# A change to a kernel

A Trainium2 kernel in raw Bass. Each change is traced through the code before it is run; then its result is given, and at the end why.

## The inputs

The reference program's inputs, by name, type and shape:

~~~text
L0_attn_x: float32 [2, 1024, 512]
L0_attn_Wq: float32 [512, 512]
L0_attn_bq: float32 [512]
L0_attn_Wk: float32 [512, 512]
L0_attn_bk: float32 [512]
L0_attn_Wv: float32 [512, 512]
L0_attn_bv: float32 [512]
L0_attn_Wg: float32 [512, 512]
L0_attn_bg: float32 [512]
L0_attn_Wo: float32 [512, 512]
L0_attn_bo: float32 [512]
L0_ffn_Wr: float32 [512, 32]
L0_ffn_Wg: float32 [32, 512, 352]
L0_ffn_Wu: float32 [32, 512, 352]
L0_ffn_Wd: float32 [32, 352, 512]
L0_ffn_Wsg: float32 [512, 1408]
L0_ffn_Wsu: float32 [512, 1408]
L0_ffn_Wsd: float32 [1408, 512]
L0_ffn_Wse: float32 [512, 1]
L0_c: float32 [2, 512]
L0_wmod: float32 [512, 3072]
~~~

## The kernel

This version passes the check below. Parts that the changes do not touch are left out, as marked.

~~~python
import concourse.bass as bass
from concourse import mybir
from contextlib import ExitStack
F32 = mybir.dt.float32
F32R = mybir.dt.float32r
BF16 = mybir.dt.bfloat16
F16 = mybir.dt.float16
I32 = mybir.dt.int32
U32 = mybir.dt.uint32
ALU = mybir.AluOpType
ACT = mybir.ActivationFunctionType
P = 128
B, T, D = 2, 1024, 512
H, DK = 16, 32
CS = 64
KC = D // P
TPB = T // P
NT = B * TPB
HG = P // DK
NG = H // HG
SW = P + HG
LN_EPS = 1e-5
DEN_EPS = 1e-6
E, TOPK, CAP = 32, 4, 64
RW = E + 2
F, FS = 352, 1408
def raw(ap):
    return ap.bitcast(F32)
# ... lines 29 to 34 left out
def wait_tile(eng, sem, j, b, d=0, per=1, k=None):
# ... lines 36 to 50 left out
def attention(nc, io, scr):
    with ExitStack() as ctx:
        def sb(name, shape, dt=F32):
            return ctx.enter_context(nc.sbuf_tensor(name, shape, dt))
# ... lines 55 to 68 left out
        NSTAGE = 3
# ... lines 70 to 81 left out
        hT = [sb(f"hT{i}", [P, 2, KC, P], F32R) for i in range(2)]
# ... lines 83 to 102 left out
        bank = [ctx.enter_context(nc.psum_tensor(f"bank{i}", [P, D], F32)) for i in range(4)]
        psS = ctx.enter_context(nc.psum_tensor("psS", [P, 2, 512], F32))
        psN = ctx.enter_context(nc.psum_tensor("psN", [P, 2, 512], F32))
        waited_pool, waited_dve, waited_sp = (io[f"waited_{e}"] for e in ("pool", "dve", "sp"))
# ... lines 107 to 153 left out
        with nc.Block() as block:
# ... lines 155 to 270 left out
                        pool.tensor_tensor(h2[bl], h2[bl], mod["sb"][:, bl, :], ALU.add).then_inc(h2_done, 1)
# ... lines 272 to 500 left out
            def _(pe):
# ... lines 502 to 529 left out
                def step(j, b):
# ... lines 531 to 538 left out
                    if real(j, b, 1):
# ... lines 540 to 542 left out
                        for c in range(2):
                            wait_tile(pe, state_done, j, b, 1, 2, c)
                            rows = slice(c * CS, (c + 1) * CS)
                            for g in range(NG):
                                last = nc.tensor.matmul(psS[:, g // 2, (g % 2) * SW:(g % 2 + 1) * SW],
# ... lines 548 to 567 left out
                    if real(j, b, 1):
# ... lines 569 to 571 left out
                        for g in range(NG):
                            last = nc.tensor.transpose(bank[3][:, g * P:(g + 1) * P], feat[bl][:, g * P:(g + 1) * P],
# ... lines 574 to 587 left out
                    if real(j, b, 1):
# ... lines 589 to 592 left out
                        for c in range(2):
                            wait_tile(pe, blocks_done, j, b, 1, 2, c + 1)
                            for g in range(NG):
                                last = nc.tensor.matmul(psN[c * CS:(c + 1) * CS, g // 2, (g % 2) * SW:(g % 2 + 1) * SW],
                                                        qT[:, g, c * CS:(c + 1) * CS], blocks[c][:, g, :],
                                                        start=True, stop=True)
                        last.then_inc(n_mm, 1)
                run_steps(pe, step)
FCH = FS // P
GROUP = 3
NGROUPS = -(-FCH // GROUP)
SUB = 4
UNITS = NT // SUB
XPU = 4
FIRST_X = 2
LAST_X = FIRST_X + E // XPU
TABLE_COLS = 8 + E + 2 * NT + P
FX = -(-F // P)
RAW_SLOTS = 4
S1 = CAP // 8
def chunks_of(g):
    return GROUP if g < NGROUPS - 1 else FCH - GROUP * (NGROUPS - 1)
def chunk_no(u, c, last):
# ... lines 616 to 666 stand in the diff
            return ctx.enter_context(nc.sbuf_tensor(name, shape, dt))
        def sem(name):
            return ctx.enter_context(nc.semaphore(name))
        logits, ident = io["logits"], io["ident"]
        FD = GROUP * D
        x2s = sb("x2s", [P, NT, D])
        gb = sb("gb", [P, B, D])
        ws = [sb(f"ws{c}", [P, 2, 3 * D], F32R) for c in range(GROUP)]
        ws_raw = sb("ws_raw", [P, 3 * D])
        hT = sb("h2T_unit", [P, SUB, 2, KC, P], F32R)
        guT = [sb(f"guT{c}", [P, 2, SUB * P], F32R) for c in range(GROUP)]
        sil = sb("sil", [P, SUB * P])
        gu = sb("gu", [P, SUB * P])
        dn_tmp = [sb(f"dn_tmp{i}", [P, D]) for i in range(2)]
        sig4 = sb("sig4", [P, SUB])
        wx_raw = sb("wx_raw", [P, RAW_SLOTS, FX * D])
        wx = [sb(f"wx_{n}", [P, 2, FX * D], F32R) for n in ("gate", "up", "down")]
        rows = [sb(f"rows{i}", [P, D]) for i in range(2)]
        xs = [sb(f"xs{i}", [P, 2, KC, P], F32R) for i in range(2)]
        low_g, low_u = sb("low_g", [CAP, F]), sb("low_u", [CAP, F])
        xg, xu = sb("xg", [CAP, F]), sb("xu", [CAP, F])
        xgu = sb("xgu", [CAP, FX * P])
        xguT = sb("xguT", [P, FX, P], F32R)
        low_y = sb("low_y", [CAP, D])
        ye = sb("ye", [CAP, D])
        sig = sb("sig", [P, NT])
# ... lines 693 to 699 stand in the diff
        used = [0]
        def take(n):
            used[0] += n
            return free[:, used[0] - n:used[0]]
        def by_tile(ap, n=E):
            return ap.rearrange("p (t e) -> p t e", e=n)
        PE_ = NT * E
        prob = by_tile(take(PE_))
        one_hot_flat, picked_flat = take(TOPK * PE_), take(TOPK * PE_)
        one_hot = one_hot_flat.rearrange("p (t k e) -> p t k e", k=TOPK, e=E)
        picked = picked_flat.rearrange("p (t k e) -> p t k e", k=TOPK, e=E)
# ... lines 711 to 714 left out
        before = take(P // 2).bitcast(BF16)
# ... lines 716 to 730 left out
        inv_i = sb("inv_i", [P, 2, 8], I32)
        bankA = [ctx.enter_context(nc.psum_tensor(f"bankA{i}", [P, D], F32)) for i in range(2)]
        bankB = [ctx.enter_context(nc.psum_tensor(f"bankB{i}", [P, D], F32)) for i in range(2)]
        psXG = ctx.enter_context(nc.psum_tensor("psXG", [P, D], F32))
        psXU = ctx.enter_context(nc.psum_tensor("psXU", [P, D], F32))
        psT = ctx.enter_context(nc.psum_tensor("psT", [P, D], F32))
# ... lines 737 to 739 left out
        x2_in, gb_in, table_in, hT_in = sem("x2_in"), sem("gb_in"), sem("table_in"), sem("hT_in")
        wgu_in, wgu_hi, wgu_lo = sem("wgu_in"), sem("wgu_hi"), sem("wgu_lo")
        wdn_in, wdn_hi, wdn_lo = sem("wdn_in"), sem("wdn_hi"), sem("wdn_lo")
        gate_mm, up_mm, sil_done, gu_done = sem("gate_mm"), sem("up_mm"), sem("sil_done"), sem("gu_done")
        gu_hi, gu_lo = sem("gu_hi"), sem("gu_lo")
        dn_mm, dn_evac, dn_added, sig4_done = sem("dn_mm"), sem("dn_evac"), sem("dn_added"), sem("sig4_done")
        wx_in = [sem(f"wx_in{i}") for i in range(RAW_SLOTS)]
        wxg_hi, wxd_hi = sem("wxg_hi"), sem("wxd_hi")
        wxg_lo, wxd_lo = sem("wxg_lo"), sem("wxd_lo")
# ... lines 749 to 753 left out
        xd_mm, y_low, ye_add, ye_out = sem("xd_mm"), sem("y_low"), sem("ye_add"), sem("ye_out")
        slot_copied, w_copied = sem("slot_copied"), sem("w_copied")
        y_in = [[sem(f"y_in{i}{k}") for k in range(TOPK)] for i in range(2)]
        cm_step, cm_done, cb_added = sem("cm_step"), sem("cm_done"), sem("cb_added")
        r_chain, r_exp, r_pe, r_consts = sem("r_chain"), sem("r_exp"), sem("r_pe"), sem("r_consts")
        r_dve, tok_moved, out_done = sem("r_dve"), sem("tok_moved"), sem("out_done")
        waited_pool, waited_pe = io["waited_pool"], io["waited_pe"]
        ye_rows = scr["ye"].rearrange("e c d -> (e c) d")
        h2_rows = scr["h2"].rearrange("b j p d -> (b j p) d")
        h2T_tiles = scr["h2T"].rearrange("b j p n -> p (b j) n")
# ... lines 764 to 766 left out
        cm = [free[:, (8 + i) * D:(9 + i) * D] for i in range(2)]
        gu_w, down_w = slice(0, 2 * D), slice(2 * D, 3 * D)
        def raw_value(m, x):
            per_unit = 64
            return per_unit * x + sum(32 if k % 3 == 2 else 16 for k in range(m % RAW_SLOTS, m + 1, RAW_SLOTS))
        def tile_no(kind, s, r):
            return 4 * (s - 2) + r if kind == "combine4" else 2 * UNITS + 2 * s + r
        def tile_uses(kind, s, r):
            return 2 * (s - 2) + r // 2 + 1 if kind == "combine4" else UNITS + s + 1
        def tile_batch(kind, s, r):
            return 0 if kind == "combine4" else 1
        with nc.Block() as block:
            @block.sync
            def _(sp):
                sp.dma_start(tables[:], io["tables"]).then_inc(table_in, 16)
                def load_gu(n):
                    if n:
                        sp.wait_ge(wgu_lo, n)
                    sp.dma_start(ws_raw[:, gu_w], io["ws"][n][:, gu_w]).then_inc(wgu_in, 16)
                def load_down(n):
                    if n:
                        sp.wait_ge(wdn_lo, n)
                    sp.dma_start(ws_raw[:, down_w], io["ws"][n][:, down_w]).then_inc(wdn_in, 16)
                load_gu(0)
                sp.dma_start(raw(hT[:].rearrange("p i s c t -> p i (s c t)")), h2T_tiles[:, 0:SUB, :]).then_inc(hT_in, 16)
                load_down(0)
                for n in range(1, GROUP):
                    load_gu(n)
# ... lines 795 to 851 stand in the diff
                pool.memset(xgu[:, F:FX * P], 0.0).then_inc(r_consts, 1)
                pool.memset(ones, 1.0).then_inc(r_consts, 1)
                pool.wait_ge(x2_in, 16)
                def unit(g, s, kind, order):
# ... lines 856 to 862 stand in the diff
                                pool.tensor_copy(tok_now[:], tok_of_slot[:, bass.ds(x * 2, 2)]).then_inc(tok_copied, 1)
                                pool.wait_ge(tok_copied, x + 1)
                                pool.sem_inc(waited_pool, 1)
# ... lines 866 to 871 stand in the diff
                            if r == 0 and not (isinstance(u, int) and u == 0):
                                pool.wait_ge(dn_added, SUB * u)
                            if r == 0 and kind == "combine4":
                                pool.wait_ge(cb_added, tile_no(kind, s, 2) + 1)
                            if r == 0 and kind == "combine2":
                                pool.wait_ge(cb_added, tile_no(kind, s, 1) + 1)
                            pool.tensor_tensor(x2s[:, i], x2s[:, i], dn_tmp[r % 2][:], ALU.add).then_inc(dn_added, 1)
                        elif what == "fetch":
                            i = tile_no(kind, s, r)
                            if r == 0:
# ... lines 882 to 906 stand in the diff
                def split_down_w(n, c):
                    act.wait_ge(wdn_in, 16 * (n + 1))
                    nc.scalar.copy(ws[c][:, 0, down_w], ws_raw[:, down_w]).then_inc(wdn_hi, 1)
                for n in range(GROUP):
                    split_gu_w(n, n)
                    split_down_w(n, n)
                def unit(g, s, kind, order):
                    u, x = UNITS * g + s, UNITS * g + s - FIRST_X
                    e0 = x * XPU
                    for what, r in order:
                        q, e = chunk_no(u, r, g == NGROUPS - 1), e0 + r
                        if what == "gate":
                            act.wait_ge(gate_mm, q + 1)
                            if not (isinstance(q, int) and q == 0):
                                act.wait_ge(gu_done, q)
                            nc.scalar.activation(sil[:], pair[r][0][:], ACT.Silu).then_inc(sil_done, 1)
                        elif what == "up":
                            act.wait_ge(gu_done, q + 1)
                            if not (isinstance(u, int) and u == 0):
                                act.wait_ge(dn_mm, SUB * u)
                            nc.scalar.copy(guT[r][:, 0], gu[:]).then_inc(gu_hi, 1)
                        elif what == "new_gu":
                            act.wait_ge(up_mm, q + 1)
                            split_gu_w(GROUP * (g + 1) + r, r)
                        elif what == "new_down":
                            act.wait_ge(dn_mm, SUB * u)
                            split_down_w(GROUP * g + r, r)
                        elif what == "route" and r == 0:
# ... lines 935 to 946 stand in the diff
                            act.wait_ge(wx_in[slot], raw_value(3 * r + 2, x))
                            nc.scalar.copy(wx[2][:, 0], wx_raw[:, slot]).then_inc(wxd_hi, 1)
                        elif what == "rows":
                            act.wait_ge(rows_mm, 1 + 2 * x + r + 1)
# ... lines 951 to 961 stand in the diff
                            act.wait_ge(mid_mm, 1 + e + 1)
                            act.wait_ge(xd_mm, 1 + e)
                            nc.scalar.copy(xguT[:, :, 0:CAP], psT[:, 0:FX * CAP].rearrange("p (c m) -> p c m", c=FX))\
                                .then_inc(mid_hi, 1)
                        elif what == "exp_down":
# ... lines 967 to 975 stand in the diff
                               (ye_add, 1), (cm_done, 2)):
                    dve.sem_inc(s_, v_)
                links = [0]
                def link(ins):
                    links[0] += 1
                    ins.then_inc(r_chain, 1)
                    dve.wait_ge(r_chain, links[0])
                def split_gu_w(n, c):
                    dve.wait_ge(wgu_hi, n + 1)
                    nc.vector.tensor_tensor(ws[c][:, 1, gu_w], ws_raw[:, gu_w], raw(ws[c][:, 0, gu_w]), ALU.subtract)\
                        .then_inc(wgu_lo, 1)
                def split_down_w(n, c):
                    dve.wait_ge(wdn_hi, n + 1)
                    nc.vector.tensor_tensor(ws[c][:, 1, down_w], ws_raw[:, down_w], raw(ws[c][:, 0, down_w]), ALU.subtract)\
# ... lines 990 to 993 left out
                def route(r):
                    v = nc.vector
                    if r == 0:
# ... lines 997 to 999 left out
                        v.tensor_tensor(prob, logits[:, :, 0:E], small[:, 0].unsqueeze(2).broadcast_to((P, NT, E)),
                                        ALU.subtract).then_inc(r_dve, 1)
# ... lines 1002 to 1005 left out
                        for t in range(NT):
                            last = v.max(top[:, t], prob[:, t])
                        link(last)
                        for t in range(NT):
                            last = v.max_index(top_i[:, t], top[:, t], prob[:, t])
# ... lines 1011 to 1041 left out
                    elif r == 3:
# ... lines 1043 to 1047 left out
                        v.tensor_tensor(digit0, digit0, token_id.unsqueeze(2).broadcast_to((P, NT, E * S1)), ALU.mult)\
                            .then_inc(r_dve, 1)
                    else:
                        dve.wait_ge(r_pe, 2)
                        for h in range(2):
                            src = (psXG if h == 0 else psXU)[:, 0:P].rearrange("p (e c) -> p c e", c=S1)
                            link(v.tensor_tensor(inv[:, h], src, own_half.unsqueeze(1).broadcast_to((P, S1, NT)), ALU.mult))
                        link(v.tensor_reduce(inv_f[:], inv[:], axis=mybir.AxisListType.X, op=ALU.add))
                        v.tensor_copy(inv_i[:], inv_f[:]).then_inc(r_dve, 1)
                def unit(g, s, kind, order):
                    u, x = UNITS * g + s, UNITS * g + s - FIRST_X
# ... lines 1059 to 1071 stand in the diff
                            split_gu_w(GROUP * (g + 1) + r, r)
                        elif what == "new_down":
                            split_down_w(GROUP * g + r, r)
                        elif what == "down":
                            if r == 0:
                                dve.wait_ge(r_exp, 2)
                                if g == 0 and isinstance(s, int) and s == 0:
                                    dve.wait_ge(gb_in, 16)
                                else:
                                    dve.wait_ge(dn_evac, SUB * u)
                                nc.vector.tensor_copy(sig4[:], sig[:, bass.ds(s * SUB, SUB)]).then_inc(sig4_done, 1)
                                dve.wait_ge(sig4_done, u + 1)
                            dve.wait_ge(dn_mm, SUB * u + r + 1)
                            if not (isinstance(u, int) and u == 0 and r < 2):
                                dve.wait_ge(dn_added, SUB * u + r - 1)
                            nc.vector.scalar_tensor_tensor(dn_tmp[r % 2][:], down_bank[r][:], sig4[:, r:r + 1],
# ... lines 1088 to 1098 stand in the diff
                                                    ALU.subtract).then_inc(wxd_lo, 1)
                        elif what == "rows":
                            dve.wait_ge(rows_hi, 2 * x + r + 1)
# ... lines 1102 to 1112 stand in the diff
                            nc.vector.tensor_tensor(xgu[:, 0:F], xg[:], xu[:], ALU.mult).then_inc(xgu_done, 1)
                        elif what == "mid":
                            dve.wait_ge(mid_hi, e + 1)
                            nc.vector.tensor_tensor(xguT[:, :, CAP:P], psT[:, 0:FX * CAP].rearrange("p (c m) -> p c m", c=FX),
# ... lines 1117 to 1123 stand in the diff
                            nc.vector.tensor_copy(w_now[:], w_top[:, i, :]).then_inc(w_copied, 1)
                            dve.wait_ge(w_copied, i + 1)
                            dve.wait_ge(y_in[r % 2][0], 16 * tile_uses(kind, s, r))
                            if r >= 2:
                                dve.wait_ge(cb_added, i - 1)
                            nc.vector.tensor_scalar(cm[r % 2], y_buf[r % 2][0], w_now[:, 0:1], None, ALU.mult)\
                                .then_inc(cm_step, 1)
                            for k in range(1, TOPK):
                                dve.wait_ge(cm_step, TOPK * i + k)
                                dve.wait_ge(y_in[r % 2][k], 16 * tile_uses(kind, s, r))
                                nc.vector.scalar_tensor_tensor(cm[r % 2], y_buf[r % 2][k], w_now[:, k:k + 1], cm[r % 2],
                                                               ALU.mult, ALU.add).then_inc(cm_step, 1)
# ... lines 1136 to 1142 stand in the diff
                    pe.sem_inc(s_, 1)
                def product(out_, pairs):
                    passes = [(l[i], r[k]) for l, r in pairs for i, k in ((0, 0), (0, 1), (1, 0))]
                    for n, (l, r) in enumerate(passes):
                        last = nc.tensor.matmul(out_, l, r, start=n == 0, stop=n == len(passes) - 1)
                    return last
                def halves(ap, cols):
                    return ap[:, 0, cols], ap[:, 1, cols]
                def in_unit(part, c):
                    return hT[:, :, part, c, :]
                def unit(g, s, kind, order):
                    u, x = UNITS * g + s, UNITS * g + s - FIRST_X
                    e0, nch = x * XPU, chunks_of(g)
                    first = isinstance(u, int) and u == 0
                    for what, r in order:
                        q, e = chunk_no(u, r, g == NGROUPS - 1), e0 + r
                        if what in ("gate", "up"):
                            which = 0 if what == "gate" else 1
                            if what == "gate":
                                pe.wait_ge(wgu_lo, GROUP * g + r + 1)
                                if r == 0:
                                    pe.wait_ge(hT_in, 16 * (u + 1))
                            if r == 0 and not first:
                                pe.wait_ge(dn_evac, SUB * u - 1 + which)
# ... lines 1167 to 1178 left out
                        elif what == "route" and r == 1:
# ... lines 1180 to 1182 left out
                            for t in range(NT - 1):
                                left = NT - 1 - t
                                last = nc.tensor.matmul(psXG[:, (t + 1) * E:NT * E], ones,
# ... lines 1186 to 1188 left out
                        elif what == "route" and r == 3:
                            pe.wait_ge(r_dve, 3)
                            for h, ps in ((0, psXG), (1, psXU)):
                                for t in range(NT):
                                    last = nc.tensor.matmul(ps[:, 0:P], digit1[:, t, h * P:(h + 1) * P],
                                                            digit0[:, t, h * P:(h + 1) * P], start=t == 0, stop=t == NT - 1)
                            last.then_inc(r_pe, 1)
                        elif what == "rows":
# ... lines 1197 to 1199 left out
                            for c in range(KC):
                                last = nc.tensor.transpose(psT[:, c * P:(c + 1) * P], v[:, c, :], ident[:])
                            last.then_inc(rows_mm, 1)
                        elif what == "gu":
                            pe.wait_ge(rows_lo, 1 + 2 * x + r // 2 + 1)
                            pe.wait_ge(wxg_lo, 2 + 2 * (e + 1))
                            pe.wait_ge(xadd, 1 + e)
                            for c in range(KC):
                                for ps, w in ((psXG, wx[0]), (psXU, wx[1])):
                                    for part in range(2):
                                        last = nc.tensor.matmul(ps[:, 0:F], xs[r // 2][:, r % 2, c, :],
                                                                w[:, part, c * F:(c + 1) * F],
                                                                start=c == 0 and part == 0, stop=c == KC - 1 and part == 1)
                            last.then_inc(xgu_mm, 1)
                        elif what == "mid":
# ... lines 1215 to 1219 left out
                            pe.sem_inc(waited_pe, 1)
                            for c in range(FX):
                                last = nc.tensor.transpose(psT[:, c * CAP:(c + 1) * CAP], xgu[:, c * P:(c + 1) * P],
                                                           ident[0:CAP, 0:CAP])
                            last.then_inc(mid_mm, 1)
                        elif what == "exp_down":
                            pe.wait_ge(mid_lo, 1 + e + 1)
                            pe.wait_ge(wxd_lo, 2 + e + 1)
                            pe.wait_ge(ye_add, 1 + e)
                            for c in range(FX):
                                k = min(P, F - c * P)
                                for part in range(2):
# ... lines 1232 to 1238 stand in the diff
        "slots": nc.dram_tensor("slots_scratch", (E * CAP,), I32).ap(),
        "gb": nc.dram_tensor("gb_scratch", (P, B, D), F32).ap(),
        "x2": nc.dram_tensor("x2_scratch", (B, TPB, P, D), F32).ap(),
        "h2": nc.dram_tensor("h2_scratch", (B, TPB, P, D), F32).ap(),
        "h2T": nc.dram_tensor("h2T_scratch", (B, TPB, P, 2 * D), F32).ap(),
    }
    with ExitStack() as ctx:
        both = {**ins, "logits": ctx.enter_context(nc.sbuf_tensor("logits", [P, NT, RW], F32)),
                "ident": ctx.enter_context(nc.sbuf_tensor("ident", [P, P], F32))}
        for e in ("pool", "dve", "sp", "pe"):
            both[f"waited_{e}"] = ctx.enter_context(nc.semaphore(f"waited_{e}"))
        attention(nc, both, scr)
        ffn(nc, both, scr, out)
_OUTS = [((B, T, D), "float32")]
def _layout(inputs):
# ... lines 1254 to 1262 left out
    rows, cols = np.arange(P)[:, None] // DK, np.concatenate([np.arange(P) // DK, np.arange(HG)])[None]
# ... lines 1264 to 1297 left out
~~~

## The check

Each version is built for the chip and then run in the instruction-level simulator with its race detector on. The run must end, and the outputs must be finite and agree with the reference within bounds. A version can fail by a data race, a semaphore race, a deadlock, NaN or inf, wrong values, a read of memory that it has not written, or a refusal by the build. The simulator fills memory that was never written with NaN and refuses most reads of bytes that still belong to an earlier tile. The race detector takes semaphore waits and drains, with what follows from them, as order. Queue order serves between TensorE's matmuls and transposes, except in the row-tile case below; on another engine it does not order a compute instruction's write after an earlier compute instruction's read, whatever the distance. It also counts as data races, when nothing orders them, two engines on one PSUM bank and 32-partition quadrant, reads included; two matmuls from different row tiles of one tiling mode into one bank and quadrant; and two Pool instructions in which different Q7 cores both read or both write the same 16 partitions, the cores being counted from each operand's start partition. A wait on an engine's compute instruction covers its earlier compute instructions. Most reads of SBUF or PSUM bytes last written under another tensor's name are refused, padding included.

## Change 1, to the kernel above

~~~diff
--- before.py
+++ after.py
@@ -616,51 +616,91 @@
     if last:
         return GROUP * UNITS * (NGROUPS - 1) + chunks_of(NGROUPS - 1) * (u - UNITS * (NGROUPS - 1)) + c
     return GROUP * u + c
-ROUTING0 = [("gate", 0), ("up", 0), ("route", 0), ("gate", 1), ("up", 1), ("route", 1), ("gate", 2), ("up", 2),
-            ("route", 2), ("down", 0), ("down", 1), ("down", 2), ("down", 3)]
-ROUTING1 = [("gate", 0), ("route", 3), ("up", 0), ("route", 4), ("gate", 1), ("up", 1), ("gate", 2), ("up", 2),
-            ("down", 0), ("down", 1), ("down", 2), ("down", 3)]
-WITH_X = [("gather", 0), ("gather", 1), ("split_gu", 0), ("gate", 0), ("rows", 0), ("up", 0), ("split_d", 0),
-          ("gu", 0), ("split_gu", 1), ("gate", 1), ("mid", 0), ("up", 1), ("gu", 1), ("split_gu", 2),
-          ("exp_down", 0), ("split_d", 1), ("gate", 2), ("mid", 1), ("rows", 1), ("up", 2), ("gu", 2),
-          ("split_gu", 3), ("exp_down", 1), ("split_d", 2), ("down", 0), ("mid", 2), ("down", 1), ("gu", 3),
-          ("exp_down", 2), ("split_d", 3), ("down", 2), ("mid", 3), ("down", 3), ("exp_down", 3)]
-COMBINE4 = [("fetch", 0), ("gate", 0), ("up", 0), ("fetch", 1), ("combine", 0), ("gate", 1), ("up", 1), ("fetch", 2),
-            ("combine", 1), ("gate", 2), ("up", 2), ("fetch", 3), ("combine", 2), ("down", 0), ("down", 1),
-            ("down", 2), ("down", 3), ("combine", 3)]
-COMBINE2 = [("fetch", 0), ("gate", 0), ("up", 0), ("fetch", 1), ("combine", 0), ("gate", 1), ("up", 1),
-            ("combine", 1), ("down", 0), ("down", 1), ("down", 2), ("down", 3), ("store", 0)]
+def per_engine(order):
+    fine = []
+    for what, r in order:
+        fine += [("mult", r), ("gu_lo", r)] if what == "up" else [(what, r)]
+    return {"pe": order, "act": order, "pool": order, "dve": fine, "sp": [x for x in order if x[0] == "route"] + [("hT", 0)]}
+ROUTING0 = per_engine([("gate", 0), ("up", 0), ("route", 0), ("gate", 1), ("up", 1), ("route", 1), ("gate", 2),
+                       ("up", 2), ("route", 2), ("down", 0), ("down", 1), ("down", 2), ("down", 3)])
+ROUTING1 = per_engine([("gate", 0), ("route", 3), ("up", 0), ("route", 4), ("gate", 1), ("up", 1), ("gate", 2),
+                       ("up", 2), ("down", 0), ("down", 1), ("down", 2), ("down", 3)])
+for engine, items in (("sp", [("weights", 4)]), ("pool", [("gather", 0), ("gather", 1)]),
+                      ("act", [("split_g", 4), ("split_u", 4), ("split_d", 4)]),
+                      ("dve", [("split_g", 4), ("split_u", 4), ("split_d", 4)])):
+    ROUTING1[engine] = ROUTING1[engine] + items
+WITH_X = {
+    "pe": [("rows", 0), ("gate", 0), ("gu", 0), ("up", 0), ("mid", 0), ("gate", 1), ("exp_down", 0), ("gu", 1),
+           ("up", 1), ("mid", 1), ("gate", 2), ("rows", 1), ("exp_down", 1), ("gu", 2), ("up", 2), ("mid", 2),
+           ("exp_down", 2), ("down", 0), ("gu", 3), ("down", 1), ("down", 2), ("mid", 3), ("down", 3), ("exp_down", 3)],
+    "act": [("rows", 0), ("gate", 0), ("low", 0), ("split_g", 1), ("silu", 0), ("split_u", 1), ("up", 0), ("mid", 0),
+            ("gate", 1), ("exp_down", 0), ("split_d", 1), ("low", 1), ("split_g", 2), ("silu", 1), ("split_u", 2),
+            ("up", 1), ("mid", 1), ("gate", 2), ("rows", 1), ("exp_down", 1), ("split_d", 2), ("low", 2),
+            ("split_g", 3), ("silu", 2), ("split_u", 3), ("up", 2), ("mid", 2), ("exp_down", 2), ("split_d", 3),
+            ("low", 3), ("split_g", 4), ("silu", 3), ("split_u", 4), ("mid", 3), ("exp_down", 3), ("split_d", 4)],
+    "dve": [("rows", 0), ("sum", 0), ("xmul", 0), ("mult", 0), ("split_g", 1), ("mid", 0), ("gu_lo", 0), ("split_u", 1),
+            ("exp_down", 0), ("split_d", 1), ("sum", 1), ("xmul", 1), ("mult", 1), ("split_g", 2), ("mid", 1),
+            ("gu_lo", 1), ("split_u", 2), ("rows", 1), ("exp_down", 1), ("split_d", 2), ("sum", 2), ("xmul", 2),
+            ("mult", 2), ("split_g", 3), ("mid", 2), ("gu_lo", 2), ("split_u", 3), ("exp_down", 2), ("down", 0),
+            ("split_d", 3), ("sum", 3), ("xmul", 3), ("down", 1), ("split_g", 4), ("down", 2), ("mid", 3),
+            ("split_u", 4), ("down", 3), ("exp_down", 3), ("split_d", 4)],
+    "pool": [("ye_out", 0), ("ye_out", 1), ("gather", 0), ("gather", 1), ("ye_out", 2), ("down", 0), ("down", 1),
+             ("down", 2), ("down", 3), ("ye_out", 3)],
+    "sp": [("weights", 1), ("weights", 2), ("weights", 3), ("hT", 0), ("weights", 4)],
+}
+COMBINE4 = per_engine([("fetch", 0), ("gate", 0), ("up", 0), ("fetch", 1), ("combine", 0), ("gate", 1), ("up", 1),
+                       ("fetch", 2), ("combine", 1), ("gate", 2), ("up", 2), ("fetch", 3), ("combine", 2), ("down", 0),
+                       ("down", 1), ("down", 2), ("down", 3), ("combine", 3)])
+COMBINE2 = per_engine([("fetch", 0), ("gate", 0), ("up", 0), ("fetch", 1), ("combine", 0), ("gate", 1), ("up", 1),
+                       ("combine", 1), ("down", 0), ("down", 1), ("down", 2), ("down", 3)])
+def last_experts(order):
+    return {e: [x for x in items if x[0] != "gather" and x[1] != 4] for e, items in order.items()}
+def stores(order, *back):
+    first, last = [("store", n) for n in back if n], [("store", n) for n in back if not n]
+    return {**order, "sp": first + [x for x in order["sp"] if last == [] or x[0] != "hT"] + last}
+def insert(items, at, after):
+    out = []
+    for x in items:
+        new = at.get(x, [])
+        out += [x] + new if after else new + [x]
+    return out
 def with_next_group(order, chunks):
-    out = []
-    for item in order:
-        out.append(item)
-        if item[0] == "up" and item[1] < chunks:
-            out.append(("new_gu", item[1]))
-    return out
+    gu = [("new_gu", c) for c in range(chunks)]
+    sp = order["sp"]
+    if ("weights", 1) in sp:
+        sp = insert(sp, {("weights", c + 1): [gu[c]] for c in range(chunks)}, False)
+    else:
+        sp = gu + sp
+    return {**order, "act": insert(order["act"], {("up", c): [gu[c]] for c in range(chunks)}, True),
+            "dve": insert(order["dve"], {("gu_lo", c): [gu[c]] for c in range(chunks)}, True),
+            "sp": insert(sp, {("hT", 0): [("next_down", 0)]}, True)}
 def with_new_down(order, chunks):
-    out, before = [], {("up", 0): 0, ("gate", 1): 1, ("up", 1): 2}
-    for item in order:
-        if before.get(item, chunks) < chunks:
-            out.append(("new_down", before[item]))
-        out.append(item)
-    return out
-def run_units(eng, unit):
-    unit(0, 0, "routing0", ROUTING0)
-    unit(0, 1, "routing1", ROUTING1)
-    unit(0, 2, "experts", WITH_X)
-    unit(0, 3, "experts", with_next_group(WITH_X, chunks_of(1)))
-    unit(1, 0, "experts", with_new_down(WITH_X, chunks_of(1)))
+    new = [("new_down", c) for c in range(chunks)]
+    later = lambda name: {(name, c - 1): [new[c]] for c in range(1, chunks)}
+    sp = order["sp"]
+    sp = insert(sp, {("weights", c): [new[c]] for c in range(1, chunks)}, True) \
+        if ("weights", 1) in sp else new[1:] + sp
+    return {**order, "act": insert(insert(order["act"], {("up", 0): [new[0]]}, False), later("up"), True),
+            "dve": insert(insert(order["dve"], {("mult", 0): [new[0]]}, False), later("gu_lo"), True), "sp": sp}
+def run_units(eng, name, unit):
+    def run(g, s, kind, order):
+        unit(g, s, kind, order[name])
+    run(0, 0, "routing0", ROUTING0)
+    run(0, 1, "routing1", ROUTING1)
+    run(0, 2, "experts", WITH_X)
+    run(0, 3, "experts", with_next_group(WITH_X, chunks_of(1)))
+    run(1, 0, "experts", with_new_down(WITH_X, chunks_of(1)))
     with eng.Fori(1, 3) as s:
-        unit(1, s, "experts", WITH_X)
-    unit(1, 3, "experts", with_next_group(WITH_X, chunks_of(2)))
-    unit(2, 0, "experts", with_new_down(WITH_X, chunks_of(2)))
-    unit(2, 1, "experts", WITH_X)
-    unit(2, 2, "combine4", COMBINE4)
-    unit(2, 3, "combine4", with_next_group(COMBINE4, chunks_of(3)))
-    unit(3, 0, "combine2", with_new_down(COMBINE2, chunks_of(3)))
+        run(1, s, "experts", WITH_X)
+    run(1, 3, "experts", with_next_group(WITH_X, chunks_of(2)))
+    run(2, 0, "experts", with_new_down(WITH_X, chunks_of(2)))
+    run(2, 1, "experts", last_experts(WITH_X))
+    run(2, 2, "combine4", COMBINE4)
+    run(2, 3, "combine4", with_next_group(COMBINE4, chunks_of(3)))
+    run(3, 0, "combine2", with_new_down(COMBINE2, chunks_of(3)))
     with eng.Fori(1, 3) as s:
-        unit(3, s, "combine2", COMBINE2)
-    unit(3, 3, "combine2", COMBINE2)
+        run(3, s, "combine2", stores(COMBINE2, 1))
+    run(3, 3, "combine2", stores(COMBINE2, 1, 0))
 def ffn(nc, io, scr, out):
     with ExitStack() as ctx:
         def sb(name, shape, dt=F32):
@@ -693,7 +733,7 @@
         w_top = sb("w_top", [P, NT, TOPK])
         slot_top = sb("slot_top", [P, NT, TOPK], I32)
         w_now = sb("w_now", [P, TOPK])
-        slot_now = sb("slot_now", [P, TOPK], I32)
+        slot_now = [sb(f"slot_now{i}", [P, TOPK], I32) for i in range(2)]
         tok_of_slot = sb("tok_of_slot", [P, E // 2], I32)
         tok_now = sb("tok_now", [P, 2], I32)
         free = wx_raw[:].rearrange("p s n -> p (s n)")
@@ -795,57 +835,57 @@
                     load_down(n)
                 sp.dma_start(gb[:], scr["gb"]).then_inc(gb_in, 16)
                 sp.dma_start(x2s[:], x2_tiles).then_inc(x2_in, 16)
+                def load_expert(x, r):
+                    for m in range(3 * r, 3 * r + 3):
+                        e, slot = x * XPU + r, m % RAW_SLOTS
+                        old_e, old = x * XPU + (m - RAW_SLOTS) // 3, (m - RAW_SLOTS) % 3
+                        if not (isinstance(old_e, int) and old_e < 0):
+                            if old == 2:
+                                sp.wait_ge(wxd_lo, 2 + old_e + 1)
+                            else:
+                                sp.wait_ge(wxg_lo, 2 + 2 * old_e + old + 1)
+                        if m % 3 < 2:
+                            w = io["wg_x"] if m % 3 == 0 else io["wu_x"]
+                            sp.dma_start(wx_raw[:, slot, 0:KC * F], w[e].rearrange("(p c) f -> p (c f)", c=KC))\
+                              .then_inc(wx_in[slot], 16)
+                        else:
+                            w, full = io["wd_x"][e], F // P
+                            sp.dma_start(wx_raw[:, slot, 0:full * D].rearrange("p (c n) -> p c n", n=D),
+                                         w[0:full * P].rearrange("(c p) n -> p c n", p=P)).then_inc(wx_in[slot], 16)
+                            sp.dma_start(wx_raw[0:F - full * P, slot, full * D:FX * D], w[full * P:F])\
+                              .then_inc(wx_in[slot], 16)
                 def unit(g, s, kind, order):
                     u = UNITS * g + s
-                    if not (isinstance(u, int) and u == 0):
-                        sp.wait_ge(up_mm, chunk_no(u, 0, g == NGROUPS - 1))
-                        sp.dma_start(raw(hT[:].rearrange("p i s c t -> p i (s c t)")), h2T_tiles[:, bass.ds(s * SUB, SUB), :])\
-                          .then_inc(hT_in, 16)
-                    if kind == "routing1":
-                        sp.wait_ge(r_dve, 4)
-                        sp.dma_start(scr["slots"].rearrange("(h p c) -> p h c", h=2, p=P), inv_i[:]).then_inc(tok_moved, 16)
-                        sp.wait_ge(tok_moved, 16)
-                        with nc.allow_non_contiguous_dma("2048 slot numbers, once"):
-                            sp.dma_start(tok_of_slot[:], scr["slots"].rearrange("(n p) -> p n", p=P)).then_inc(tok_moved, 16)
-                        sp.wait_ge(tok_moved, 32)
-                    weights = [(what, GROUP * (g + 1) + c if what == "new_gu" else GROUP * g + c)
-                               for what, c in order if what in ("new_gu", "new_down")]
-                    if ("new_gu", GROUP * (g + 1)) in weights:
-                        weights.append(("new_down", GROUP * (g + 1)))
-                    elif ("new_down", GROUP * g) in weights:
-                        weights.remove(("new_down", GROUP * g))
-                    def load(what, n):
-                        (load_gu if what == "new_gu" else load_down)(n)
-                    if kind == "experts":
-                        x = u - FIRST_X
-                        for m in range(3 * XPU):
-                            if m % 3 == 0 and weights and (m or weights[0][0] == "new_gu"):
-                                load(*weights.pop(0))
-                            e, slot = x * XPU + m // 3, m % RAW_SLOTS
-                            old = m - RAW_SLOTS
-                            old_e = x * XPU + old // 3
-                            if old % 3 == 2:
-                                sp.wait_ge(wxd_lo, 2 + old_e + 1)
-                            else:
-                                sp.wait_ge(wxg_lo, 2 + 2 * old_e + old % 3 + 1)
-                            if m % 3 < 2:
-                                w = io["wg_x"] if m % 3 == 0 else io["wu_x"]
-                                sp.dma_start(wx_raw[:, slot, 0:KC * F], w[e].rearrange("(p c) f -> p (c f)", c=KC))\
-                                  .then_inc(wx_in[slot], 16)
-                            else:
-                                w, full = io["wd_x"][e], F // P
-                                sp.dma_start(wx_raw[:, slot, 0:full * D].rearrange("p (c n) -> p c n", n=D),
-                                             w[0:full * P].rearrange("(c p) n -> p c n", p=P)).then_inc(wx_in[slot], 16)
-                                sp.dma_start(wx_raw[0:F - full * P, slot, full * D:FX * D], w[full * P:F])\
-                                  .then_inc(wx_in[slot], 16)
-                    while weights:
-                        load(*weights.pop(0))
-                    if kind == "combine2":
-                        for t in ([] if isinstance(s, int) and s == 0 else [s - 1]) + ([s] if isinstance(s, int) and s == 3 else []):
+                    x = u - FIRST_X
+                    for what, r in order:
+                        if what == "route" and r == 4:
+                            sp.wait_ge(r_dve, 4)
+                            sp.dma_start(scr["slots"].rearrange("(h p c) -> p h c", h=2, p=P), inv_i[:])\
+                              .then_inc(tok_moved, 16)
+                            sp.wait_ge(tok_moved, 16)
+                            with nc.allow_non_contiguous_dma("2048 slot numbers, once"):
+                                sp.dma_start(tok_of_slot[:], scr["slots"].rearrange("(n p) -> p n", p=P))\
+                                  .then_inc(tok_moved, 16)
+                            sp.wait_ge(tok_moved, 32)
+                        elif what == "weights":
+                            load_expert(x, r)
+                        elif what == "hT":
+                            sp.wait_ge(up_mm, chunk_no(u, chunks_of(g), g == NGROUPS - 1))
+                            nxt = (s + 1) % UNITS if isinstance(s, int) else s + 1
+                            sp.dma_start(raw(hT[:].rearrange("p i s c t -> p i (s c t)")),
+                                         h2T_tiles[:, bass.ds(nxt * SUB, SUB), :]).then_inc(hT_in, 16)
+                        elif what == "new_gu":
+                            load_gu(GROUP * (g + 1) + r)
+                        elif what == "next_down":
+                            load_down(GROUP * (g + 1))
+                        elif what == "new_down":
+                            load_down(GROUP * g + r)
+                        elif what == "store":
+                            t = s - r
                             sp.wait_ge(dn_added, SUB * (UNITS * g + t + 1))
                             sp.dma_start(out_tiles[:, bass.ds(t * SUB, SUB), :], x2s[:, bass.ds(t * SUB, SUB), :])\
                               .then_inc(out_done, 16)
-                run_units(sp, unit)
+                run_units(sp, "sp", unit)
                 sp.wait_ge(out_done, 16 * UNITS)
             @block.gpsimd
             def _(pool):
@@ -856,7 +896,7 @@
                     u = UNITS * g + s
                     for what, r in order:
                         if what == "gather":
-                            x = u - FIRST_X
+                            x = u - FIRST_X + 1
                             if r == 0:
                                 pool.wait_ge(rows_mm, 1 + 2 * x)
                                 pool.wait_ge(tok_moved, 32)
@@ -866,6 +906,11 @@
                             pool.indirect_dma_start(rows[r][:], None, h2_rows,
                                                     bass.IndirectOffsetOnAxis(tok_now[:, r:r + 1], 0))\
                                 .then_inc(rows_in[r], 16)
+                        elif what == "ye_out":
+                            e = (u - FIRST_X) * XPU + r
+                            pool.wait_ge(ye_add, 1 + e + 1)
+                            pool.sem_inc(waited_pool, 1)
+                            pool.dma_start(scr["ye"][e], ye[:]).then_inc(ye_out, 16)
                         elif what == "down":
                             i = s * SUB + r
                             pool.wait_ge(dn_evac, SUB * u + r + 1)
@@ -882,25 +927,17 @@
                                 pool.wait_ge(wxg_lo, 2 + 2 * E)
                                 pool.wait_ge(wxd_lo, 2 + E)
                             pool.wait_ge(cm_done, i + 1)
-                            if r:
-                                pool.wait_ge(y_in[1 - r % 2][TOPK - 1], 16 * tile_uses(kind, s, r - 1))
-                            pool.tensor_copy(slot_now[:], slot_top[:, i, :]).then_inc(slot_copied, 1)
-                            pool.wait_ge(ye_out, 16 * (E + 1))
+                            pool.tensor_copy(slot_now[r % 2][:], slot_top[:, i, :]).then_inc(slot_copied, 1)
+                            pool.wait_ge(ye_out, 16 * E)
                             pool.wait_ge(slot_copied, i + 1)
                             pool.sem_inc(waited_pool, 1)
                             for k in range(TOPK):
                                 pool.indirect_dma_start(y_buf[r % 2][k], None, ye_rows,
-                                                        bass.IndirectOffsetOnAxis(slot_now[:, k:k + 1], 0))\
+                                                        bass.IndirectOffsetOnAxis(slot_now[r % 2][:, k:k + 1], 0))\
                                     .then_inc(y_in[r % 2][k], 16)
-                        elif what == "combine":
-                            i = tile_no(kind, s, r)
-                            pool.wait_ge(cm_done, 3 + i)
-                            pool.wait_ge(dn_added, SUB * u + (SUB if r == 3 else 0))
-                            pool.tensor_tensor(x2s[:, i], x2s[:, i], cm[r % 2], ALU.add).then_inc(cb_added, 1)
-                run_units(pool, unit)
+                run_units(pool, "pool", unit)
             @block.scalar
             def _(act):
-                act.sem_inc(ye_out, 16)
                 def split_gu_w(n, c):
                     act.wait_ge(wgu_in, 16 * (n + 1))
                     nc.scalar.copy(ws[c][:, 0, gu_w], ws_raw[:, gu_w]).then_inc(wgu_hi, 1)
@@ -935,12 +972,12 @@
                             act.wait_ge(r_dve, 1)
                             nc.scalar.activation(prob, prob, ACT.Exp).then_inc(r_exp, 1)
                             nc.scalar.activation(sig[:], logits[:, :, E], ACT.Sigmoid).then_inc(r_exp, 1)
-                        elif what == "split_gu":
+                        elif what in ("split_g", "split_u"):
+                            i = 0 if what == "split_g" else 1
+                            slot = (3 * r + i) % RAW_SLOTS
                             act.wait_ge(xgu_mm, 1 + e)
-                            for i in range(2):
-                                act.wait_ge(wx_in[(3 * r + i) % RAW_SLOTS], raw_value(3 * r + i, x))
-                                nc.scalar.copy(wx[i][:, 0, 0:KC * F], wx_raw[:, (3 * r + i) % RAW_SLOTS, 0:KC * F])\
-                                    .then_inc(wxg_hi, 1)
+                            act.wait_ge(wx_in[slot], raw_value(3 * r + i, x))
+                            nc.scalar.copy(wx[i][:, 0, 0:KC * F], wx_raw[:, slot, 0:KC * F]).then_inc(wxg_hi, 1)
                         elif what == "split_d":
                             act.wait_ge(xd_mm, 1 + e)
                             slot = (3 * r + 2) % RAW_SLOTS
@@ -951,11 +988,12 @@
                             act.wait_ge(xgu_mm, 1 + e0)
                             nc.scalar.copy(xs[r][:].rearrange("p h c m -> p c h m")[:, :, :, 0:CAP],
                                            psT[:].rearrange("p (c h m) -> p c h m", c=KC, h=2)).then_inc(rows_hi, 1)
-                        elif what == "gu":
+                        elif what == "low":
                             act.wait_ge(xgu_mm, 1 + e + 1)
                             act.wait_ge(xadd, 1 + e)
                             nc.scalar.copy(low_g[:], psXG[CAP:P, 0:F]).then_inc(xlow, 1)
                             nc.scalar.copy(low_u[:], psXU[CAP:P, 0:F]).then_inc(xlow, 1)
+                        elif what == "silu":
                             act.wait_ge(xsum, e + 1)
                             nc.scalar.activation(xg[:], xg[:], ACT.Silu).then_inc(xsil, 1)
                         elif what == "mid":
@@ -967,9 +1005,7 @@
                             act.wait_ge(xd_mm, 1 + e + 1)
                             act.wait_ge(ye_add, 1 + e)
                             nc.scalar.copy(low_y[:], psY[CAP:P, :]).then_inc(y_low, 1)
-                            act.wait_ge(ye_add, 1 + e + 1)
-                            act.dma_start(scr["ye"][e], ye[:]).then_inc(ye_out, 16)
-                run_units(act, unit)
+                run_units(act, "act", unit)
             @block.vector
             def _(dve):
                 for s_, v_ in ((wxg_lo, 2), (wxd_lo, 2), (rows_lo, 1), (xadd, 1), (xgu_done, 1), (mid_lo, 1),
@@ -1059,13 +1095,14 @@
                     e0 = x * XPU
                     for what, r in order:
                         q, e = chunk_no(u, r, g == NGROUPS - 1), e0 + r
-                        if what == "up":
+                        if what == "mult":
                             dve.wait_ge(up_mm, q + 1)
                             dve.wait_ge(sil_done, q + 1)
                             if not (isinstance(q, int) and q == 0):
                                 dve.wait_ge(gu_hi, q)
                                 dve.wait_ge(gu_lo, q)
                             nc.vector.tensor_tensor(gu[:], sil[:], pair[r][1][:], ALU.mult).then_inc(gu_done, 1)
+                        elif what == "gu_lo":
                             dve.wait_ge(gu_hi, q + 1)
                             nc.vector.tensor_tensor(guT[r][:, 1], gu[:], raw(guT[r][:, 0]), ALU.subtract).then_inc(gu_lo, 1)
                         elif what == "new_gu":
@@ -1088,11 +1125,11 @@
                                                            gb[:, s // 2, :], ALU.mult, ALU.mult).then_inc(dn_evac, 1)
                         elif what == "route":
                             route(r)
-                        elif what == "split_gu":
-                            for i in range(2):
-                                dve.wait_ge(wxg_hi, 2 * e + i + 1)
-                                nc.vector.tensor_tensor(wx[i][:, 1, 0:KC * F], wx_raw[:, (3 * r + i) % RAW_SLOTS, 0:KC * F],
-                                                        raw(wx[i][:, 0, 0:KC * F]), ALU.subtract).then_inc(wxg_lo, 1)
+                        elif what in ("split_g", "split_u"):
+                            i = 0 if what == "split_g" else 1
+                            dve.wait_ge(wxg_hi, 2 * e + i + 1)
+                            nc.vector.tensor_tensor(wx[i][:, 1, 0:KC * F], wx_raw[:, (3 * r + i) % RAW_SLOTS, 0:KC * F],
+                                                    raw(wx[i][:, 0, 0:KC * F]), ALU.subtract).then_inc(wxg_lo, 1)
                         elif what == "split_d":
                             dve.wait_ge(wxd_hi, e + 1)
                             nc.vector.tensor_tensor(wx[2][:, 1], wx_raw[:, (3 * r + 2) % RAW_SLOTS], raw(wx[2][:, 0]),
@@ -1102,11 +1139,12 @@
                             v = xs[r][:].rearrange("p h c m -> p c h m")
                             nc.vector.tensor_tensor(v[:, :, :, CAP:P], psT[:].rearrange("p (c h m) -> p c h m", c=KC, h=2),
                                                     raw(v[:, :, :, 0:CAP]), ALU.subtract).then_inc(rows_lo, 1)
-                        elif what == "gu":
+                        elif what == "sum":
                             dve.wait_ge(xlow, 2 * e + 2)
                             dve.wait_ge(xgu_done, 1 + e)
                             nc.vector.tensor_tensor(xg[:], psXG[0:CAP, 0:F], low_g[:], ALU.add).then_inc(xsum, 1)
                             nc.vector.tensor_tensor(xu[:], psXU[0:CAP, 0:F], low_u[:], ALU.add).then_inc(xadd, 1)
+                        elif what == "xmul":
                             dve.wait_ge(xsil, e + 1)
                             dve.wait_ge(xadd, 1 + e + 1)
                             dve.wait_ge(mid_mm, 1 + e)
@@ -1117,7 +1155,8 @@
                                                     raw(xguT[:, :, 0:CAP]), ALU.subtract).then_inc(mid_lo, 1)
                         elif what == "exp_down":
                             dve.wait_ge(y_low, e + 1)
-                            dve.wait_ge(ye_out, 16 * (1 + e))
+                            if not (isinstance(e, int) and e == 0):
+                                dve.wait_ge(ye_out, 16 * e)
                             nc.vector.tensor_tensor(ye[:], psY[0:CAP, :], low_y[:], ALU.add).then_inc(ye_add, 1)
                         elif what == "combine":
                             i = tile_no(kind, s, r)
@@ -1136,7 +1175,10 @@
                             dve.wait_ge(cm_step, TOPK * (i + 1))
                             nc.vector.tensor_tensor(cm[r % 2], cm[r % 2], gb[:, tile_batch(kind, s, r), :], ALU.mult)\
                                 .then_inc(cm_done, 1)
-                run_units(dve, unit)
+                            dve.wait_ge(cm_done, 3 + i)
+                            dve.wait_ge(dn_added, SUB * u)
+                            nc.vector.tensor_tensor(x2s[:, i], x2s[:, i], cm[r % 2], ALU.add).then_inc(cb_added, 1)
+                run_units(dve, "dve", unit)
             @block.tensor
             def _(pe):
                 for s_ in (rows_mm, xgu_mm, mid_mm, xd_mm):
@@ -1232,7 +1274,7 @@
                                     last = nc.tensor.matmul(psY[:], xguT[0:k, c, :], wx[2][0:k, part, c * D:(c + 1) * D],
                                                             start=c == 0 and part == 0, stop=c == FX - 1 and part == 1)
                             last.then_inc(xd_mm, 1)
-                run_units(pe, unit)
+                run_units(pe, "pe", unit)
 def adaln_block(nc, ins, out):
     scr = {
         "ye": nc.dram_tensor("ye_scratch", (E, CAP, D), F32).ap(),
~~~

### Trace

1. Hunks in order.
 - Orders: one list per engine; "up" becomes "mult"/"gu_lo" on DVE; expert splits r=1..4 replace r=0..3; gathers and `hT` loads run one unit early; `insert`, `last_experts`, `stores`.
 - `slot_now` becomes two tensors of 16 bytes per partition.
 - SP: `load_expert`, `hT`, `next_down`, `store` become items.
 - Pool: gather `x = u - FIRST_X + 1`; `ye_out` DMA; fetch drops a `y_in` wait; the combine add goes.
 - ACT: the `ye_out` preset goes; `split_g`/`split_u`, `low`/`silu`; its `ye` DMA goes.
 - DVE: the same splits; `ye_out` wait shifted; the combine add into `x2s` arrives.
 - PE: only `run_units`.

2. Does r=4 address the right slot and count? ROUTING1 has u=1, x=-1, so e = -4+4 = 0. m=12,13,14 use slots 0,1,2. `raw_value(12,-1)` = -64+(16+16+32+16) = 16; m=13 gives 16; m=14 gives -64+96 = 32. In `load_expert(-1,4)`, `old_e` is -2,-1,-1, so waits are skipped. At x=0, r=1: m=3 has old_e=-1 and skips; m=4 waits `wxg_lo` 3; m=5 waits 4. Middle, x=3, r=2: m=6 has old=2, old_e=12, and waits `wxd_lo` 15, the split of expert 12. Splits total 1 + 7·4 + 3 = 32, since `last_experts` drops r=4, so `2 + 2 * E` and `2 + E` are reached exactly.

3. Do the early weights overwrite router scratch in `wx_raw`? SP's ROUTING1 order is route 3, route 4, hT, weights 4. It passes `sp.wait_ge(r_dve, 4)`, and DVE's route 4 had passed `r_pe` 2, so DVE's and PE's scratch use is finished. PE's `gu` for expert 0 writes psXG after `wxg_lo` 4, from DVE splits placed after route 4's PSUM reads. Partitions 96–127 of the down slots still hold `wx_raw`'s own earlier bytes; the m-to-slot map is unchanged. Closed.

4. `hT`: unit u waits `chunk_no(u, chunks_of(g), ...)`: u=0 gives 3, u=7 gives 24, u=14 gives 36+4+2 = 42. That is the last "up", and earlier gates finish first because the Trainium skill's TensorE page has matmuls complete in program order. `nxt` is 1 at u=0, 0 at s=3, and s+1 in loops. Unit 15 loses its hT item through `last == []` being false. PE's `16 * (u + 1)` matches one load per unit, with one in flight.

5. Gather: x=0 in ROUTING1, x=1..7 in u=2..8, none in u=9: eight in all. `rows_mm >= 1 + 2 * x` means both transposes of the preceding expert unit are done, so `rows` is free. Could Pool block? It does ye_out 0, 1, then gather; PE issues rows 1 before exp_down 1, so the wait is met before or with `ye_add` for r=1.

6. `ye`: ACT's preset of 16 is gone. DVE for expert e waits `16 * e`, skipped at e=0; Pool's DMA for e waits `1 + e + 1` on `ye_add`, preset 1. One DMA is in flight at a time. The final fetch waits 16·32 = 512, the full count of 32 DMAs. DVE's exp_down 3 needs ye_out 2, which Pool places before its downs. No cycle.

7. Is there a cycle through the new orders? PE: rows0, gate0, gu0 (weights split in the previous unit), up0, mid0. ACT low0 → DVE sum0 → ACT silu0 → DVE xmul0, mult0 → ACT up0, mid0 → DVE mid0, gu_lo0. ACT split_g1 and split_u1 need only SP weights 1. PE gu1 needs DVE split_u1, reached after gu_lo0. Later: PE gate2, rows1 → ACT rows1 → DVE rows1 → PE gu2. Tail: PE down0, gu3 → ACT low3 → DVE sum3 → ACT silu3 → DVE xmul3 → PE mid3. Weights 4 wait on up2 and split_d2, neither of which needs them. PE's printed waits agree; some of its waits are left out, but its relative order of rows and mid, and of gate, up and down, is unchanged.

8. Next group: SP new_gu1 waits for DVE new_gu0, placed after gu_lo0, which of this unit's expert loads needs only weights 1, loaded earlier. new_down1 follows weights 1 and needs DVE new_down0, placed before mult0; ACT has new_down0 before up0. next_down waits for old splits already done. At group 3, new_gu 0,1 precede hT and resolve alike.

9. Fetch: can `slot_now[r % 2]` be overwritten while a DMA reads it? Tile i waits `cm_done` i+1; with preset 2 that means tile i-2 finished, and DVE had waited for all four of its `y_in` semaphores. The removed wait is replaced.

10. Combine on DVE: it lost the extra `SUB` for r=3. Does Pool write the same tile? (2,2): tile 3 against downs 8–11. (2,3): tile 7 against 12–15. Disjoint. Combine2 at s=3: tiles 14,15 against 12–15, but Pool's r=0 waits `cb_added` 16. Earlier Pool writes to each tile are covered by `dn_added` SUB·u. The gb product is covered by `cm_done, 3 + i`.

11. New same-engine hazard: the add reads cm[0], and the next unit's r=0 product rewrites it without the `r >= 2` wait. By the check's rule, queue order on VectorE does not order a compute instruction's write after an earlier compute instruction's read, so a wait or an explicit drain is needed. `dve.wait_ge(w_copied, i + 1)` comes before that product; its increment belongs to a DVE copy issued after the add, so it covers the add. Closed there.

12. Stores: (3,3) does t=2 then t=3. `dn_added` 60 follows Pool's unit-14 `cb_added` wait of 14, covering tiles 8–11; 64 follows 16. Four stores give 64 on `out_done`.

13. Operands: the new DVE add has both inputs in SBUF at partition 0; Pool's DMA moves SBUF to DRAM. Both are legal.

14. No fault stands. The riskiest access is DVE's add into `x2s` with `cm` reused across units, closed by `w_copied` and by Pool's `cb_added` waits. Left-out PE waits leave some doubt; the forecast is a pass.

Verdict before the run: it passes the check (chance of passing: 83 in 100).

### Result

The version passed the check.

## Why change 1 passed

A near version failed with a data race:

~~~text
RaceCondition: Single-core race (core 0)
WRITE(slot_now) without proper synchronization with prior op READ(slot_now) that updates y_in10 to 32, but this WRITE only waited on y_in10 >= 16.
Prior Instruction I-3509 :  PL DMACopy out=[dt.float32@wx_raw_set+2048:[[6144, 128], [1, 512]]] in=[dt.float32@ye_scratch_set:[[512, 2048], [1, 512]], dt.int32@slot_now_set:[[4, 128], [1, 1]], R[Pool_last_index_3507]] queue=qPoolDynamic mode=Copy oob_is_err=True cce_op=AluOpType.bypass single_packet=False ant_dge_precooked=False  update:S[y_in10]+=16
[cut]
~~~

From that version to this one:

~~~diff
--- before.py
+++ after.py
@@ -734,5 +734,5 @@
         slot_top = sb("slot_top", [P, NT, TOPK], I32)
         w_now = sb("w_now", [P, TOPK])
-        slot_now = sb("slot_now", [P, TOPK], I32)
+        slot_now = [sb(f"slot_now{i}", [P, TOPK], I32) for i in range(2)]
         tok_of_slot = sb("tok_of_slot", [P, E // 2], I32)
         tok_now = sb("tok_now", [P, 2], I32)
@@ -928,7 +928,5 @@
                                 pool.wait_ge(wxd_lo, 2 + E)
                             pool.wait_ge(cm_done, i + 1)
-                            if r:
-                                pool.wait_ge(y_in[1 - r % 2][TOPK - 1], 16 * tile_uses(kind, s, r - 1))
-                            pool.tensor_copy(slot_now[:], slot_top[:, i, :]).then_inc(slot_copied, 1)
+                            pool.tensor_copy(slot_now[r % 2][:], slot_top[:, i, :]).then_inc(slot_copied, 1)
                             pool.wait_ge(ye_out, 16 * E)
                             pool.wait_ge(slot_copied, i + 1)
@@ -936,5 +934,5 @@
                             for k in range(TOPK):
                                 pool.indirect_dma_start(y_buf[r % 2][k], None, ye_rows,
-                                                        bass.IndirectOffsetOnAxis(slot_now[:, k:k + 1], 0))\
+                                                        bass.IndirectOffsetOnAxis(slot_now[r % 2][:, k:k + 1], 0))\
                                     .then_inc(y_in[r % 2][k], 16)
                 run_units(pool, "pool", unit)
~~~

The easiest place to break was the index tile of the combine's fetch. Pool's `tensor_copy` fills it, and four indirect DMAs read it after Pool has moved on. Here tile i writes `slot_now[r % 2]` after `pool.wait_ge(cm_done, i + 1)`. With the preset of 2, that means tiles up to i-2 are finished. DVE waits on all four `y_in` semaphores of a tile before its `cm_done` increment, and `r % 2` equals the parity of i, so the last readers of that tensor are done.

The near version had one `slot_now`. Its `y_in` wait stood under `if r:`, so r=0 had none. The message names a DMA that takes `y_in10` to 32. `tile_uses` is 2 at (2,2), r=3, so it is tile 3's k=0 DMA. The unprotected write is likely tile 4's copy at (2,3), r=0. Its `cm_done` 5 finishes tiles 0 to 2 only, and tile 1 gives just `y_in10` 16, as printed.

In the kernel before the change, Pool's own "combine" item waited `cm_done, 3 + i` before the next unit; moving that add to DVE took the wait from Pool. The deciding rule comes from the message: a compute instruction's write over an indirect DMA's index tile must be ordered after the DMA's full count.

The trace in hindsight. The forecast was right, and step 9 decided it: its count of `cm_done` is correct. Step 7 has one false sentence and one that is incomplete. "ACT split_g1 and split_u1 need only SP weights 1": both also run `act.wait_ge(xgu_mm, 1 + e)`, so they need PE's gu 0. "Weights 4 wait on up2 and split_d2": m=13 and m=14 have `m - RAW_SLOTS` of 9 and 10 (`old` 0 and 1), so they also wait for expert 3's split_g and split_u (`wxg_lo` 9 and 10 at x=0). Neither closes a cycle. Step 7 also rested on left-out PE waits; the pass settles that doubt for the simulator, not for the chip (not run).

To carry over. When work moves from one engine to another, list the waits that left with it, and check every overwrite of an indirect DMA's index tile, the first one of the next unit included, against the full completion of the DMAs that read it.
